# A change to a kernel

A Trainium2 kernel in raw Bass. Each change is traced through the code before it is run; then its result is given, and at the end why.

## The kernel

This version passes the check below. Parts that the changes do not touch are left out, as marked.

~~~python
from contextlib import ExitStack
import numpy as np
import concourse.bass as bass
from concourse import mybir
F32 = mybir.dt.float32
BF16 = mybir.dt.bfloat16
I32 = mybir.dt.int32
U32 = mybir.dt.uint32
U8 = mybir.dt.uint8
ALU = mybir.AluOpType
ACT = mybir.ActivationFunctionType
AX = mybir.AxisListType
P = 128
D = 128
B = 4
S = 256
QT = S // P
# ... lines 18 to 27 left out
    def end(self, name):
        assert self.names[self.turn % len(self.names)] == name, (self.names[self.turn % len(self.names)], name)
        self.turn += 1
        return self.sem, 1
    def done(self, name, turn=0):
        return self.sem, turn * len(self.names) + self.place[name]
# ... lines 34 to 37 left out
def lasting(chip, name, names):
    of = chip.lasting.get(name)
    chip.lasting[name] = Steps(of.sem, names, of.begun + of.turn) if of else Steps(chip.stay.enter_context(chip.nc.semaphore(name)), names)
    return chip.lasting[name]
def fp(handle):
    return handle[tuple(slice(None) for _ in handle.shape)]
def stage_sems(nc, ctx, label):
    return [ctx.enter_context(nc.semaphore(f"{label}_{e}_steps")) for e in ("pe", "dve", "act", "pool")] + \
        [ctx.enter_context(nc.semaphore(f"{label}_loads"))]
# ... lines 47 to 50 left out
        sb = lambda n, s: ctx.enter_context(nc.sbuf_tensor(f"{label}_{n}", s, F32))
        self.y = sb("y", [P, QT, D])
        self.stats = sb("stats", [P, QT, 6])
        self.mv = sb("mv", [P, QT, 2])
        self.rstd = sb("rstd", [P, QT])
def tail_dve(nc, eng, chip, t, dve, pool, turn, addend, residual, seq=None, of=""):
# ... lines 57 to 60 left out
        last = nc.vector.bn_stats(t.stats[:, q, :], t.y[:, q, :])
# ... lines 62 to 65 left out
        last = nc.vector.bn_aggr(t.mv[:, q, :], t.stats[:, q, :])
# ... lines 67 to 69 left out
        last = nc.vector.tensor_scalar(chip.x_tok[:, seq, q, :], t.y[:, q, :], t.mv[:, q, 0:1], t.rstd[:, q:q + 1],
                                       ALU.subtract, ALU.mult)
    last.then_inc(*dve.end("normed" + of))
def tail_pool(nc, eng, chip, t, dve, pool, turn, of=""):
# ... lines 74 to 76 left out
    nc.gpsimd.tensor_tensor(fp(t.rstd), fp(t.rstd), chip.neghalf[:, 0:QT], ALU.pow).then_inc(*pool.end("rstd" + of))
# ... lines 78 to 80 left out
        last = nc.vector.bn_stats(t.stats[:, q, :], t.y[:, q, :])
# ... lines 82 to 86 left out
        last = nc.vector.bn_aggr(t.mv[:, q, :], t.stats[:, q, :])
# ... lines 88 to 91 left out
        last = nc.vector.tensor_scalar(chip.x_tok[:, b, q, :], t.y[:, q, :], t.mv[:, q, 0:1], t.rstd[:, q:q + 1], ALU.subtract, ALU.mult)
# ... lines 93 to 102 left out
class Count:
# ... lines 104 to 106 left out
        self.before, self.by = self.value, by
# ... lines 108 to 111 left out
    def landed(self):
        self.value += 16
        return self.sem, 16
    def of(self, k):
        return self.sem, self.before + self.by * (k + 1)
# ... lines 117 to 121 left out
    def end(self, name):
        assert self.names[self.turn] == name, (self.names[self.turn], name)
        self.turn += 1
        return self.count.one()
    def done(self, name):
        return self.count.of(self.place[name])
def counted(chip, name, by=1):
    if name not in chip.counts:
        chip.counts[name] = Count(chip.stay.enter_context(chip.nc.semaphore(name)))
    return chip.counts[name].begin(by)
def stepped(chip, name, names):
    return Named(counted(chip, name), names)
# ... lines 134 to 136 left out
    def __init__(self, nc, chip, ctx, label, NH, NK, turn_at=None):
        sb = lambda n, s, dt=F32: ctx.enter_context(nc.sbuf_tensor(f"{label}_{n}", s, dt))
# ... lines 139 to 142 left out
        self.last = self.U - 1
# ... lines 144 to 158 left out
        self.headed, self.inverted, self.attended = count("headed"), count("inverted"), count("attended")
# ... lines 160 to 163 left out
        self.slots = (B - 1) * G + self.close_at + 3
# ... lines 165 to 173 left out
        self.order = [self.misc[at] for at in sorted(self.misc)]
# ... lines 175 to 188 left out
    for at in range(0, P, STRIP):
# ... lines 190 to 203 left out
        for at in range(0, P, STRIP):
            eng.dma_start(h.k[at:at + h.hd, :, b, :], k1[at:at + STRIP, i, n * h.NK:(n + 1) * h.NK]).then_inc(*h.heads_in[b].landed())
def strips_shift(sp, h, between=None):
# ... lines 207 to 224 left out
        last = nc.scalar.activation(keys, fp(chip.ones).unsqueeze(1).to_broadcast([P, h.G, 512]), ACT.Copy)
    last.then_inc(*h.padded_k.one())
def strips_pe(nc, eng, chip, h, vhead, v_ready, mask=None, early=None, late=None, ahead={}):
    ps = chip.ps
# ... lines 229 to 309 left out
    for slot in range(h.slots):
        for u in range(h.U):
# ... lines 312 to 327 left out
            if (slot, u) in h.misc:
# ... lines 329 to 332 left out
                kind, b, m = job
# ... lines 334 to 336 left out
def strips_act(nc, eng, chip, h, attT=None):
    ps = chip.ps
    for slot in range(h.slots):
# ... lines 340 to 360 left out
def strips_dve(nc, eng, chip, h, c, heads_of, addend, late=None):
    ps = chip.ps
    def maxima(t, u):
# ... lines 364 to 411 left out
    for slot in range(h.slots):
        for u in range(h.U):
            if h.here(slot):
                maxima(slot, u)
            if (slot, u) in h.misc:
                kind, b, m = h.misc[slot, u]
# ... lines 418 to 429 left out
        h.added, self.stats, self.var = count("added"), count("stats"), count("var")
        self.raised, self.rstd, self.normed = count("raised"), count("rstd"), count("normed")
# ... lines 432 to 438 left out
        last = nc.tensor.transpose(chip.ps[:, MISC, qt * P:(qt + 1) * P], att[:, qt, :], chip.ident[:, :])
# ... lines 440 to 444 left out
        last = nc.tensor.matmul(out, attT[:, b % 2, qt * P:(qt + 1) * P], wo, start=True, stop=bo is None)
# ... lines 446 to 450 left out
        last = nc.tensor.transpose(chip.ps[:, bank, x * P:(x + 1) * P], chip.x_tok[:, PAIR * i + x // QT, x % QT, :], chip.ident[:, :])
# ... lines 452 to 525 left out
def l0_attn(nc, chip):
    with ExitStack() as ctx:
        sb = lambda n, s, dt=F32: ctx.enter_context(nc.sbuf_tensor(f"l0a_{n}", s, dt))
# ... lines 529 to 531 left out
        N = PAIR * S
# ... lines 533 to 538 left out
        ps, w = chip.ps, chip.w
# ... lines 540 to 681 left out
        sb = lambda n, s, dt=F32: ctx.enter_context(nc.sbuf_tensor(f"l3x_{n}", s, dt))
# ... lines 683 to 688 left out
        ps, w = chip.ps, chip.w
# ... lines 690 to 790 left out
        sb = lambda n, s, dt=F32: ctx.enter_context(nc.sbuf_tensor(f"l2a_{n}", s, dt))
        h = Strips(nc, chip, ctx, "l2a", 16, S)
        c = Closing(nc, chip, ctx, "l2a", h)
        pairs, N = range(B // PAIR), PAIR * S
# ... lines 795 to 798 left out
        ps, w = chip.ps, chip.w
# ... lines 800 to 900 left out
def l1_attn(nc, chip):
    with ExitStack() as ctx:
        sb = lambda n, s, dt=F32: ctx.enter_context(nc.sbuf_tensor(f"l1a_{n}", s, dt))
# ... lines 904 to 906 left out
        N = PAIR * S
# ... lines 908 to 917 left out
        ps, w = chip.ps, chip.w
# ... lines 919 to 1091 left out
def l3_attn(nc, chip):
    with ExitStack() as ctx:
        sb = lambda n, s: ctx.enter_context(nc.sbuf_tensor(f"l3a_{n}", s, F32))
        PAIRS, TILES = B // PAIR, PAIR * QT
        N = PAIR * S
        pe_s, dve_s, act_s, pool_s, _ = stage_sems(nc, ctx, "l3a")
        xT, rest = sb("xT", [P, PAIRS, N]), sb("rest", [P, PAIRS, TILES, D])
        low, ex, feature, v = sb("low", [P, PAIRS, 2, N]), sb("ex", [P, PAIRS, 2, N]), sb("feature", [P, PAIRS, 2, N]), sb("v", [P, PAIRS, TILES, D])
        kv, oT, y = sb("kv", [P, PAIRS, PAIR, D]), sb("oT", [P, PAIRS, N]), sb("y", [P, PAIRS, TILES, D])
        stats, mv, rstd = sb("stats", [P, PAIRS, TILES, 6]), sb("mv", [P, PAIRS, TILES, 2]), sb("rstd", [P, PAIRS, TILES])
        ps, w = chip.ps, chip.w
# ... lines 1103 to 1107 left out
        pool = Steps(pool_s, ["rest"] + both("vareps", "rstd"))
        Q, K = 0, 1
# ... lines 1110 to 1194 left out
        def _(eng):
# ... lines 1196 to 1221 left out
            def attended(i):
# ... lines 1223 to 1244 left out
        sb = lambda k, s: ctx.enter_context(nc.sbuf_tensor(f"{label}_{k}", s, F32))
        self.n, self.tiles = n, tiles
        self.m, self.eq, self.best = sb("m", [P, tiles]), sb("eq", [P, tiles, n]), sb("best", [P, tiles])
def pick_steps(p):
    return [p + s for s in ("max", "eq", "cand", "best", "pick")]
# ... lines 1250 to 1280 left out
def l0_ffn(nc, chip):
    E, TILES, AHEAD = 8, B * QT, 3
    with ExitStack() as ctx:
        sb = lambda n, s: ctx.enter_context(nc.sbuf_tensor(f"l0f_{n}", s, F32))
# ... lines 1285 to 1287 left out
        gate, one, two = sb("gate", [P, TILES, E]), sb("one", [P, TILES, E]), sb("two", [P, TILES, E])
        mx, den = sb("mx", [P, TILES]), sb("den", [P, TILES])
        prod = sb("prod", [P, AHEAD, E, D])
        stats, mv, rstd = sb("stats", [P, TILES, 6]), sb("mv", [P, TILES, 2]), sb("rstd", [P, TILES])
        ps, w = chip.ps, chip.w
        each = lambda n, count=TILES: [f"{n}{i}" for i in range(count)]
        order = ["xT0", "xT1", "logits"] + each("experts", AHEAD) + ["gateT0"]
# ... lines 1295 to 1297 left out
        picks = pick_steps("first") + ["rest"] + pick_steps("second")
        closing = {4: ["stats0", "var0"], 5: ["normed0"], 6: ["stats1", "var1"], 7: ["normed1"]}
        order = ["xT0", "gmax", "shift", "den", "rden", "gate"] + picks + ["sel", "kept", "kden", "rkden", "weight"]
# ... lines 1301 to 1306 left out
        logits = ps[:, 6, 0:TILES * E].rearrange("p (t e) -> p t e", e=E)
# ... lines 1308 to 1363 left out
            nc.vector.scalar_tensor_tensor(fp(two), fp(one), -2.0, fp(gate), ALU.mult, ALU.add).then_inc(*dve.end("rest"))
# ... lines 1365 to 1369 left out
            nc.vector.tensor_tensor(fp(gate), fp(gate), fp(one), ALU.mult).then_inc(*dve.end("kept"))
# ... lines 1371 to 1375 left out
            nc.vector.tensor_tensor(fp(gate), fp(gate), wide(den), ALU.mult).then_inc(*dve.end("weight"))
# ... lines 1377 to 1437 left out
def l1_xattn(nc, chip):
    with ExitStack() as ctx:
        sb = lambda n, s: ctx.enter_context(nc.sbuf_tensor(f"l1x_{n}", s, F32))
        pe_s, dve_s, act_s, pool_s, _ = stage_sems(nc, ctx, "l1x")
        xT, qT, rest = sb("xT", [P, B, S]), sb("qT", [P, B, S]), sb("rest", [P, B, QT, D])
# ... lines 1443 to 1445 left out
        y, stats, mv, rstd = sb("y", [P, 2, QT, D]), sb("stats", [P, B, QT, 6]), sb("mv", [P, B, QT, 2]), sb("rstd", [P, B, QT])
        ps, w = chip.ps, chip.w
# ... lines 1448 to 1453 left out
        pool = Steps(pool_s, ["rest"] + [f"{s}{b}" for b in range(B) for s in ("vareps", "rstd")])
# ... lines 1455 to 1507 left out
        def _(eng):
# ... lines 1509 to 1515 left out
            def maxima(b):
# ... lines 1517 to 1648 left out
def l2_xattn(nc, chip):
    with ExitStack() as ctx:
        sb = lambda n, s: ctx.enter_context(nc.sbuf_tensor(f"l2x_{n}", s, F32))
        pe_s, dve_s, act_s, pool_s, _ = stage_sems(nc, ctx, "l2x")
        xT, xw, rest = sb("xT", [P, B, S]), sb("xw", [P, B, S]), sb("rest", [P, B, QT, D])
# ... lines 1654 to 1658 left out
        y, stats, mv, rstd = sb("y", [P, 2, QT, D]), sb("stats", [P, B, QT, 6]), sb("mv", [P, B, QT, 2]), sb("rstd", [P, B, QT])
        ps, w = chip.ps, chip.w
# ... lines 1661 to 1692 left out
        def _(eng):
# ... lines 1694 to 1714 left out
            def attended(b):
# ... lines 1716 to 1841 left out
        def _(eng):
# ... lines 1843 to 1861 left out
            def row(b):
# ... lines 1863 to 1883 left out
            def attended(b):
# ... lines 1885 to 1935 left out
def l0_xattn(nc, chip):
    H, DH, NK = 8, 64, S2 + S
    KT, PAIRS = NK // P, H // 2
    ITEMS, N = PAIRS * QT, B * PAIRS * QT
    with ExitStack() as ctx:
        sb = lambda n, s, dt=F32: ctx.enter_context(nc.sbuf_tensor(f"l0x_{n}", s, dt))
        sem = lambda n: ctx.enter_context(nc.semaphore(f"l0x_{n}"))
        z = sb("z", [P, KT, D])
        zs, zmv, zr = sb("zs", [P, KT, 6]), sb("zmv", [P, KT, 2]), sb("zr", [P, KT])
# ... lines 1945 to 1951 left out
        ys, ymv, yr = sb("ys", [P, QT, 6]), sb("ymv", [P, QT, 2]), sb("yr", [P, QT])
        os, omv, orr = sb("os", [P, QT, 6]), sb("omv", [P, QT, 2]), sb("or", [P, QT])
        ps, w = chip.ps, chip.w
        wq, wkv = w["L0_xattn_w_q"], w["L0_xattn_w_kv"]
        row, masks, rows_set = sem("row"), sem("masks"), sem("rows_set")
# ... lines 1957 to 1964 left out
        kept_s = Steps(sem("kept"), of_b(["kv0", "kv1"] + KINDS))
# ... lines 1966 to 1973 left out
        SET = lambda n: 3 * (n % 2)
# ... lines 1975 to 2015 left out
        def _(eng):
# ... lines 2017 to 2034 left out
            def kept(name, b):
                half = b % 2
# ... lines 2037 to 2051 left out
            def maxima(n):
# ... lines 2053 to 2059 left out
            def attended(n):
# ... lines 2061 to 2180 left out
        def _(eng):
# ... lines 2182 to 2215 left out
            def scores(n):
# ... lines 2217 to 2224 left out
                at, half = SET(n), b % 2
# ... lines 2226 to 2296 left out
    return np.ascontiguousarray(np.concatenate(rows, axis=2).reshape(n * P, -1))
def l2_ffn(nc, chip):
    E, F, T, TILES, N, RING = 8, 512, B * S, B * QT, L2_TILES, 6
    C = F // P
    ROW = 2 * F + C
    with ExitStack() as ctx:
        sb = lambda n, s, dt=F32: ctx.enter_context(nc.sbuf_tensor(f"l2f_{n}", s, dt))
        sem = lambda n: ctx.enter_context(nc.semaphore(f"l2f_{n}"))
        t, k = [Tail(nc, ctx, f"l2f{i}") for i in range(B)], Pick(nc, ctx, "l2f", E, TILES)
        xT = sb("xT", [P, T])
        logits, one = sb("logits", [P, TILES, E]), sb("one", [P, TILES, E])
        oneT = sb("oneT", [E, T])
        offs, at = sb("offs", [P, TILES + 1, E]), sb("at", [P, TILES, E])
        over, tiles = sb("over", [P, E, E]), sb("tiles", [P, E])
        below, first = sb("below", [P, E, E]), sb("first", [P, E])
        slot, sent = sb("slot", [P, TILES]), sb("sent", [P, TILES], U32)
        begun, expert, wanted = sb("begun", [P, N, E]), sb("expert", [P, N]), sb("wanted", [P, N], U32)
        wr = sb("wr", [P, RING, ROW])
        xg, xgT = sb("xg", [P, N, D]), sb("xgT", [P, 2, 4 * P])
        hT, yg = sb("hT", [P, 2, F]), sb("yg", [P, N, D])
        back, kept = sb("back", [P, TILES, D]), sb("kept", [P, TILES, D])
        xs = nc.dram_tensor("l2f_xs", [N * P, D], F32, kind="Internal").ap()
        ys = nc.dram_tensor("l2f_ys", [N * P, D], F32, kind="Internal").ap()
        ps, w = chip.ps, chip.w
        emptied, scattered, stored = [counted(chip, f"slots_{s}", 16) for s in ("emptied", "scattered", "stored")]
        weights_in = [counted(chip, f"l2f_weights{n}", 16) for n in range(RING)]
        rows_in = [counted(chip, f"tile_in{g}", 16) for g in range(len(L2_GROUPS))]
        gathered = [counted(chip, f"gathered{b}", 16) for b in range(B)]
        gpe = lasting(chip, "scores", ["xT0", "xT1", "logits", "counts", "oneT", "b2"])
        gdve = lasting(chip, "maxima", ["xT0", "logits"] + pick_steps("top") + [f"off{i}" for i in range(TILES + 1)]
                       + ["over", "tiles", "below", "first", "moved", "pos", "mine", "slot", "sent", "begun", "expert", "wanted", "kept"])
        gact = lasting(chip, "weights_kept", ["xT1", "oneT"] + [f"xgT{g}" for g in range(len(L2_GROUPS))])
# ... lines 2329 to 2333 left out
        ract, rdve = lasting(chip, "weights", [f"r{j}" for j in range(N)]), lasting(chip, "attended", [f"r{j}" for j in range(N)])
        ydve = lasting(chip, "inverses", [f"y{g}" for g in range(len(L2_GROUPS))])
        dve = Steps(sem("tail_dve"), [n for b in range(B) for n in [f"sum{b}", f"stats{b}", f"var{b}"] + [f"normed{b - 1}"][:b]] + [f"normed{B - 1}"])
        pool = Steps(sem("tail_pool"), [f"{name}{b}" for b in range(B) for name in TAIL_POOL])
        h_bank = lambda j, half: (2 + j % 2, (4, 7)[j % 2])[half]
# ... lines 2339 to 2345 stand in the diff
                    .then_inc(*rows_in[g].landed())
            for g, group in enumerate(L2_GROUPS):
                sp.wait_ge(*ydve.done(f"y{g}"))
                sp.dma_start(ys[group.start * P:group.stop * P, :].rearrange("(i p) d -> p i d", p=P), yg[:, group.start:group.stop, :])\
                    .then_inc(*stored.landed())
        @block.gpsimd
        def _(eng):
            def scatter(q):
                nc.gpsimd.indirect_dma_start(xs, bass.IndirectOffsetOnAxis(ap=sent[:, q:q + 1], axis=0), chip.x_tok[:, q // QT, q % QT, :], None)\
                    .then_inc(*scattered.landed())
            def weights(j):
                if j >= RING:
                    eng.wait_ge(*mpe.done(f"y{j - RING}"))
                nc.gpsimd.indirect_dma_start(wr[:, j % RING, :], None, chip.a["L2_ffn_rows"], bass.IndirectOffsetOnAxis(ap=wanted[:, j:j + 1], axis=0))\
                    .then_inc(*weights_in[j % RING].landed())
            eng.wait_ge(*emptied.of(0))
            eng.wait_ge(*gdve.done("sent"))
# ... lines 2363 to 2370 left out
            eng.wait_ge(*stored.of(len(L2_GROUPS) - 1))
            for q in range(TILES):
                nc.gpsimd.indirect_dma_start(back[:, q, :], None, ys, bass.IndirectOffsetOnAxis(ap=sent[:, q:q + 1], axis=0))\
                    .then_inc(*gathered[q // QT].landed())
# ... lines 2375 to 2377 left out
        def _(eng):
# ... lines 2379 to 2381 left out
            eng.wait_ge(*gpe.done("logits"))
            nc.vector.tensor_tensor(fp(logits), ps[:, 7, 0:TILES * E].rearrange("p (t e) -> p t e", e=E),
                                    w["L2_ffn_bg"].unsqueeze(1).to_broadcast([P, TILES, E]), ALU.add).then_inc(*gdve.end("logits"))
            eng.wait_ge(*gdve.done("logits"))
# ... lines 2386 to 2401 left out
            nc.vector.tensor_reduce(fp(first), fp(below), AX.X, ALU.add).then_inc(*gdve.end("first"))
            eng.wait_ge(*gdve.done("first"))
# ... lines 2404 to 2406 left out
            nc.vector.tensor_tensor(fp(at), ps[:, 7, TILES * E:2 * TILES * E].rearrange("p (i e) -> p i e", e=E), fp(at), ALU.add)\
                .then_inc(*gdve.end("pos"))
            eng.wait_ge(*gdve.done("pos"))
            nc.vector.tensor_tensor(fp(at), fp(at), fp(one), ALU.mult).then_inc(*gdve.end("mine"))
            eng.wait_ge(*gdve.done("mine"))
            nc.vector.tensor_reduce(fp(slot), fp(at), AX.X, ALU.add).then_inc(*gdve.end("slot"))
            eng.wait_ge(*gdve.done("slot"))
            nc.vector.tensor_copy(fp(sent), fp(slot)).then_inc(*gdve.end("sent"))
# ... lines 2415 to 2419 left out
            nc.vector.tensor_scalar(fp(wanted), fp(expert), float(P), tops[:, 72 + N:73 + N], ALU.mult, ALU.add).then_inc(*gdve.end("wanted"))
            for j in range(N):
# ... lines 2422 to 2427 left out
                last.then_inc(*rdve.end(f"r{j}"))
# ... lines 2429 to 2448 left out
        def _(eng):
# ... lines 2450 to 2460 left out
            for j in range(N):
# ... lines 2462 to 2467 left out
                last.then_inc(*ract.end(f"r{j}"))
# ... lines 2469 to 2471 left out
        def _(eng):
            for half in range(2):
# ... lines 2474 to 2476 left out
                last.then_inc(*gpe.end(f"xT{half}"))
# ... lines 2478 to 2483 left out
            last.then_inc(*gpe.end("logits"))
# ... lines 2485 to 2498 left out
            def inner(j):
                if j == 0:
                    eng.wait_ge(*gdve.done("pos"))
# ... lines 2502 to 2504 left out
                if j >= 2:
                    eng.wait_ge(*ract.done(f"r{j - 2}"))
                    eng.wait_ge(*rdve.done(f"r{j - 2}"))
# ... lines 2508 to 2511 left out
            def outer(j):
# ... lines 2513 to 2515 left out
                eng.wait_ge(*ract.done(f"r{j}"))
                eng.wait_ge(*rdve.done(f"r{j}"))
# ... lines 2518 to 2536 left out
L3_CAPACITY = -(-5 * B * S * 2 // (4 * 7))
L3_SLOTS = -(-L3_CAPACITY // P) * P
def l3_ffn(nc, chip):
    E, F, T, TILES = 7, 512, B * S, B * QT
    C, K, N = F // P, L3_SLOTS // P, L3_SLOTS
# ... lines 2542 to 2548 stand in the diff
        m1, ex, den = sb("m1", [P, TILES]), sb("ex", [P, TILES]), sb("den", [P, TILES])
        picks, gates = sb("picks", [P, 2 * TILES, E]), sb("gates", [P, 2, TILES])
# ... lines 2551 to 2576 stand in the diff
        first = lambda r: 2 * C + (r - 1) * C
        names = []
        for g, (r, c, half) in enumerate(work):
            names += [f"ab{g}"] + ([f"acc{g - 2}"] if 2 <= g < first(1) + 2 else []) + ([f"y{r - 1}_{c - 1}"] if r > 1 and c else [])
        names += [f"y{E}_{i}" for i in range(K)]
# ... lines 2582 to 2588 stand in the diff
        written = sem("written")
        wide = lambda g: 512 if work[g][0] == 0 else N
        a = chip.a
# ... lines 2592 to 2611 stand in the diff
            sp.wait_ge(*bdve.done("normed_last"))
            sp.dma_start(batch(B - 1, 1), chip.x_tok[:, B - 1:B, :, :]).then_inc(written, 16)
            sp.wait_ge(written, 32)
        @block.gpsimd
        def _(eng):
            eng.wait_ge(*rdve.done("var"))
            nc.gpsimd.tensor_tensor(fp(zr), zmv[:, :, 1], chip.eps[:, 0:TILES], ALU.add).then_inc(*rpool.end("eps"))
            eng.wait_ge(*rpool.done("eps"))
            nc.gpsimd.tensor_tensor(fp(zr), fp(zr), chip.neghalf[:, 0:TILES], ALU.pow).then_inc(*rpool.end("rstd"))
            nc.gpsimd.memset(fp(run), 0.0).then_inc(*rpool.end("runs"))
            eng.wait_ge(*emptied.of(0))
# ... lines 2623 to 2636 stand in the diff
                nc.gpsimd.tensor_tensor(yroot[:, part], ymv[:, part, 1], chip.eps[:, part], ALU.add).then_inc(*bpool.end("eps" + which))
                eng.wait_ge(*bpool.done("eps" + which))
                nc.gpsimd.tensor_tensor(yroot[:, part], yroot[:, part], chip.neghalf[:, part], ALU.pow).then_inc(*bpool.end("rstd" + which))
        @block.vector
        def _(eng):
            def mixed(g):
                eng.wait_ge(*mact.done(f"silu{g}"))
                r, c, half = work[g]
                if r > 2:
                    eng.wait_ge(*mpe.done(f"y{r - 2}_{K - 1}"))
                elif r == 0 and g >= 2:
# ... lines 2648 to 2653 stand in the diff
            last.then_inc(*rdve.end("stats"))
            eng.wait_ge(*rdve.done("stats"))
# ... lines 2656 to 2664 stand in the diff
            eng.wait_ge(*rpe.done("logits"))
            nc.vector.tensor_copy(fp(lg), ps[:, 4, 0:TILES * E].rearrange("p (t e) -> p t e", e=E)).then_inc(*rdve.end("logits"))
            eng.wait_ge(*rdve.done("logits"))
            one, second = picks[:, 0:TILES, :], picks[:, TILES:2 * TILES, :]
            pick_first(nc, eng, chip, k, rdve, 0, "first", fp(lg), one)
            nc.vector.tensor_copy(fp(m1), fp(k.m)).then_inc(*rdve.end("m1"))
            eng.wait_ge(*rdve.done("m1"))
            nc.vector.scalar_tensor_tensor(fp(two), one, MASKED, fp(lg), ALU.mult, ALU.add).then_inc(*rdve.end("rest"))
            eng.wait_ge(*rdve.done("rest"))
            pick_first(nc, eng, chip, k, rdve, 0, "second", fp(two), second)
            nc.vector.tensor_tensor(fp(ex), fp(k.m), fp(m1), ALU.subtract).then_inc(*rdve.end("gap"))
            def placed(s):
# ... lines 2677 to 2679 left out
                a0, a1 = run[:, 0, s, :, :], run[:, 1, s, :, :]
                eng.wait_ge(*cpe.done(f"counts{s}"))
                eng.wait_ge(*rpool.done("runs"))
                nc.vector.tensor_copy(a0[:, n + 1:2 * n + 1, :], ps[:, bank, S:S + n * E].rearrange("p (i e) -> p i e", e=E)).then_inc(*cdve.end(f"run{s}"))
                for src, dst, step, before, name in ((a0, a1, 1, "run", "two"), (a1, a0, 2, "two", "four"), (a0, a1, 4, "four", "eight")):
                    eng.wait_ge(*cdve.done(f"{before}{s}"))
                    nc.vector.tensor_tensor(dst[:, n:2 * n + 1, :], src[:, n:2 * n + 1, :], src[:, n - step:2 * n + 1 - step, :], ALU.add)\
                        .then_inc(*cdve.end(f"{name}{s}"))
                eng.wait_ge(*cdve.done(f"eight{s}"))
                nc.vector.tensor_tensor(offs[:, at, :], ps[:, bank, 0:n * E].rearrange("p (i e) -> p i e", e=E), a1[:, n:2 * n, :], ALU.add)\
                    .then_inc(*cdve.end(f"pos{s}"))
                eng.wait_ge(*cdve.done(f"pos{s}"))
                if s:
                    nc.vector.tensor_tensor(offs[:, at, :], offs[:, at, :], run[:, 1, 0, 2 * n:2 * n + 1, :].to_broadcast([P, n, E]), ALU.add)\
                        .then_inc(*cdve.end("based1"))
                    eng.wait_ge(*cdve.done("based1"))
                nc.vector.scalar_tensor_tensor(keep[:, at, :], offs[:, at, :], float(L3_CAPACITY), picks[:, at, :], ALU.is_lt, ALU.mult)\
                    .then_inc(*cdve.end(f"keep{s}"))
                eng.wait_ge(*cdve.done(f"keep{s}"))
                nc.vector.scalar_tensor_tensor(offs[:, at, :], offs[:, at, :], float(L3_CAPACITY - 1), w["c_slots"][:, 0:E].unsqueeze(1)
                                               .to_broadcast([P, n, E]), ALU.min, ALU.add).then_inc(*cdve.end(f"row{s}"))
                eng.wait_ge(*cdve.done(f"row{s}"))
                nc.vector.tensor_tensor(offs[:, at, :], offs[:, at, :], picks[:, at, :], ALU.mult).then_inc(*cdve.end(f"mine{s}"))
                eng.wait_ge(*cdve.done(f"mine{s}"))
# ... lines 2704 to 2710 stand in the diff
                eng.wait_ge(*cdve.done(f"away{s}"))
                nc.vector.tensor_scalar(sent[:, at], away[:, at], w["c_slots"][:, E:E + 1], None, ALU.add).then_inc(*cdve.end(f"sent{s}"))
            placed(0)
            mixed(0)
            placed(1)
            mixed(1)
            mixed(2)
            eng.wait_ge(*ract.done("exp"))
            nc.vector.tensor_scalar(fp(den), fp(ex), 1.0, None, ALU.add).then_inc(*rdve.end("den"))
            eng.wait_ge(*rdve.done("den"))
            nc.vector.reciprocal(gates[:, 0, :], fp(den)).then_inc(*rdve.end("gate1"))
            eng.wait_ge(*rdve.done("gate1"))
            nc.vector.tensor_tensor(gates[:, 1, :], fp(ex), gates[:, 0, :], ALU.mult).then_inc(*rdve.end("gates"))
            eng.wait_ge(*rdve.done("gates"))
            nc.vector.tensor_tensor(fp(weight), fp(kept), fp(gates).rearrange("p s t -> p (s t)"), ALU.mult).then_inc(*cdve.end("weight"))
            for g in range(3, n):
                mixed(g)
            nc.vector.tensor_tensor(fp(kepty), ps[:, 6:8, :].rearrange("p a (t d) -> p (a t) d", d=D), x_tiles, ALU.add).then_inc(*bdve.end("kept"))
            eng.wait_ge(*cdve.done("weight"))
# ... lines 2730 to 2742 stand in the diff
                for q in tiles:
                    last = nc.vector.bn_stats(ystats[:, q, :], mixedy[:, q, :])
                last.then_inc(*bdve.end(f"stats{b}"))
                eng.wait_ge(*bdve.done(f"stats{b}"))
                nc.vector.memset(chip.scratch[:, 0:1], 0.0)
# ... lines 2748 to 2750 left out
            for which, part in (("", range(0, TILES - QT)), ("_last", range(TILES - QT, TILES))):
                eng.wait_ge(*bpool.done("rstd" + which))
                for q in part:
                    last = nc.vector.tensor_scalar(x_tiles[:, q, :], mixedy[:, q, :], ymv[:, q, 0:1], yroot[:, q:q + 1], ALU.subtract, ALU.mult)
                last.then_inc(*bdve.end("normed" + which))
        @block.scalar
        def _(eng):
            def rows(r):
                eng.wait_ge(*mpe.done(f"y{r}_{K - 1}"))
                nc.scalar.activation(yg[:, r - 1, :], ps[:, 5, 0:K * D], ACT.Copy).then_inc(*yact.end(f"y{r}"))
            def turned(r):
                eng.wait_ge(*tpe.done(f"xT{r}"))
                nc.scalar.activation(hx[:, r % 2, :], ps[:, 4, 0:N], ACT.Identity, bias=w["L3_ffn_ln_b"], scale=w["L3_ffn_ln_g"])\
# ... lines 2764 to 2769 stand in the diff
                if r == 1 and c == 0:
                    turned(1)
                eng.wait_ge(*mpe.done(f"ab{g}"))
                if g >= 2:
                    eng.wait_ge(*mdve.done(f"mid{g - 2}"))
# ... lines 2775 to 2779 left out
            rows(E)
        @block.tensor
        def _(eng):
            for half in range(2):
                nc.tensor.matmul(ps[:, 6 + half, :], chip.zeros[0:1, 0:P], chip.ones[0:1, 0:512], start=True, stop=False)
# ... lines 2785 to 2791 stand in the diff
                    eng.wait_ge(*rdve.done("hT0"))
                if q == 4:
                    eng.wait_ge(*ract.done("hT1"))
                last = nc.tensor.matmul(ps[:, 4, q * E:(q + 1) * E], hT[:, q * P:(q + 1) * P], w["L3_ffn_Wr"], start=True, stop=True)
            last.then_inc(*rpe.end("logits"))
            for s, pick in enumerate(("firstpick", "secondpick")):
                eng.wait_ge(*rdve.done(pick))
                if s == 0:
                    eng.wait_ge(*ract.done("hT1"))
                flat = picks[:, s * TILES:(s + 1) * TILES, :].rearrange("p i e -> p (i e)")
                nc.tensor.matmul(ps[:, (5, 4)[s], 0:TILES * E], w["c_before"], flat, start=True, stop=True)
                nc.tensor.matmul(ps[:, (5, 4)[s], S:S + TILES * E], chip.ones[:, 0:P], flat, start=True, stop=True).then_inc(*cpe.end(f"counts{s}"))
            def turn(r):
                eng.wait_ge(*loaded[r].of(3))
                if r == 1:
                    eng.wait_ge(*cdve.done("pos1"))
# ... lines 2808 to 2814 stand in the diff
                if g == 0:
                    eng.wait_ge(*loaded[0].of(2))
                if r and c == 0:
                    eng.wait_ge(*tact.done(f"hx{r}"))
                if g >= 2:
                    eng.wait_ge(*mdve.done(f"mid{g - 2}"))
                moving = hx[:, r % 2, :] if r else hT[:, half * 512:(half + 1) * 512]
                nc.tensor.matmul(ps[:, g % 2, 0:wide(g)], w1[:, r, c * P:(c + 1) * P], moving, start=True, stop=True)
                nc.tensor.matmul(ps[:, 2 + g % 2, 0:wide(g)], w3[:, r, c * P:(c + 1) * P], moving, start=True, stop=True).then_inc(*mpe.end(f"ab{g}"))
            def outer(g):
                r, c, half = work[g]
                eng.wait_ge(*mdve.done(f"mid{g}"))
                for i in range(512 // P):
                    last = nc.tensor.matmul(ps[:, 6 + half, i * D:(i + 1) * D], mid[:, g % 2, i * P:(i + 1) * P], w2[:, 0, c, :],
                                            start=False, stop=c == C - 1 and i == 512 // P - 1)
                last.then_inc(*mpe.end(f"acc{g}"))
            def rows(r, i):
                if i == 0:
                    eng.wait_ge(*mdve.done(f"mid{first(r) + C - 1}"))
                if r == 1:
                    eng.wait_ge(*cdve.done("pos0"))
                elif i == 0:
                    eng.wait_ge(*yact.done(f"y{r - 1}"))
# ... lines 2838 to 2841 left out
            for g, (r, c, half) in enumerate(work):
                if g == first(1):
                    eng.wait_ge(*cdve.done("pos1"))
# ... lines 2845 to 2855 left out
FFN_LAYERS, FFN_HEADS, FFN_DH, FFN_IN = 6, 16, 64, 341
# ... lines 2857 to 2860 left out
def l1_ffn_constants():
    f = np.float32
    half = np.arange(0, FFN_DH, 2, dtype=f)
# ... lines 2864 to 2988 left out
FED = {"y1": (3, 1), "mean": (3, 1), "var": (2, 1), "spread": (2, 1), "gate0": (4, 0), "gate1": (5, 0), "gate2": (5, 1),
# ... lines 2990 to 2998 left out
def fed(chip, name, n=P):
    bank, half = FED[name]
    return chip.ps[0:n, bank, half * S:(half + 1) * S]
def l1_ffn_layers(nc, chip, f):
    H, DH, L = FFN_HEADS, FFN_DH, FFN_LAYERS
    with ExitStack() as ctx:
# ... lines 3005 to 3020 left out
        sem = lambda n: ctx.enter_context(nc.semaphore(f"l1fb_{n}"))
# ... lines 3022 to 3101 left out
def l1_ffn_run(eng, plan, lead, step):
    def body(u):
        for name in plan:
            kind = name.rstrip("0123456789'")
# ... lines 3106 to 3130 left out
def l1_ffn_dve(nc, eng, chip, f, w):
# ... lines 3132 to 3166 left out
    def maxima(x, c):
# ... lines 3168 to 3173 left out
    def attended(x, c):
# ... lines 3175 to 3212 left out
def l1_ffn_act(nc, eng, chip, f, w):
# ... lines 3214 to 3237 left out
    def kept(x, c):
# ... lines 3239 to 3274 left out
def l1_ffn_pe(nc, eng, chip, f, w):
# ... lines 3276 to 3356 left out
    def weights_turned(x, c):
# ... lines 3358 to 3372 left out
        last.then_inc(*w.T.end(f"T{c}"))
    def attended(x):
        now = x.past(-1)
        eng.wait_ge(*w.kept.done(f"c{BEHIND - 1}", now.t))
# ... lines 3377 to 3401 left out
    def gates(x):
# ... lines 3403 to 3408 left out
        if now.real or now.past(1).real:
            eng.wait_ge(*w.kept.done("c0", now.t))
# ... lines 3411 to 3420 left out
    def out(x):
# ... lines 3422 to 3424 left out
        for i, (at, n) in enumerate(FFN_CHUNKS):
            last = nc.tensor.matmul(fed(chip, "y2"), w.w2[0:n, i, :], w.g[0:n, i, :], start=(i == 0), stop=(i == 2))
        last.then_inc(*w.feed.end("y2"))
    l1_ffn_run(eng, PE_PLAN, {"p": PROJECT, "t": PROJECT, "y": FEED, "mean": FEED, "var": FEED, "spread": FEED, "gate": FEED, "value": FEED},
               {"p": lambda x, u: (projected if u < QK else odd_window)(x, u), "t": turn, "G": values_ready, "B": band, "V": values, "S": scores,
                "T": weights_turned, "y": lambda x, n: attended(x) if n == 1 else out(x), "mean": mean, "var": variance, "spread": spread,
                "gate": gates, "value": chunk_values})
def constants():
    f = np.float32
    pos, feat = np.arange(S, dtype=f)[:, None], np.arange(D)
    freq = (f(1) / np.power(f(0.0001), f(2) * np.arange(2, dtype=f) / f(4)).astype(f)).astype(f)
    ang = (pos * freq[(feat % 4) // 2][None, :]).astype(f)
    sign = np.where(feat % 2 == 0, f(-1), f(1))[None, :]
    turn = np.stack([np.cos(ang), np.sin(ang) * sign]).astype(f)
    by_strip = np.arange(D).reshape(8, STRIPS, 4).transpose(1, 2, 0).reshape(D)
    rope = np.stack([turn * f(0.5), turn])[:, :, :, by_strip].transpose(3, 0, 1, 2)
    heads = (np.arange(P)[:, None] // 8 == np.arange(16)[None, :]).astype(f)
    token, key = np.arange(S)[:, None], np.arange(SEEN)[None, :] + np.arange(S)[:, None] // EDGE * EDGE - EDGE
    band = np.where((key >= 0) & (key <= token) & (key >= token - EDGE), f(0), f(MASKED))
    band = np.ascontiguousarray(band.reshape(QT, P, SEEN).transpose(1, 0, 2))
    lower = (np.arange(8)[None, :] < np.arange(8)[:, None]).astype(f).reshape(1, 64)
# ... lines 3446 to 3452 stand in the diff
LAYER_1 = ("l1_attn", "l1_xattn")
def program(nc, a, out, stages):
    with ExitStack() as ctx:
        sb = lambda n, s, dt=F32: ctx.enter_context(nc.sbuf_tensor(n, s, dt))
        chip = Chip()
        chip.out = out
        chip.a, chip.nc, chip.stay, chip.counts, chip.lasting = a, nc, ctx, {}, {}
        chip.ps = ctx.enter_context(nc.psum_tensor("ps", [P, 8, 512], F32))
        chip.x_tok = sb("x_tok", [P, B, QT, D])
        chip.ctx_tok = sb("ctx_tok", [P, B, CT, D])
        chip.ctxT = sb("ctxT", [P, B, S2])
# ... lines 3464 to 3470 stand in the diff
            (fp(chip.ident), a["c_ident"]),
            (fp(chip.x_tok), a["x"].rearrange("b (t p) d -> p b t d", p=P)),
            (fp(chip.ctx_tok), a["ctx_1024"].rearrange("b (t p) d -> p b t d", p=P)),
        ]
        chip.turned_weights, chip.later_loads = [], []
# ... lines 3476 to 3550 left out
~~~

## The check

Each version is built for the chip and then run in the instruction-level simulator with its race detector on. The run must end, and the outputs must be finite and agree with the reference within bounds. A version can fail by a data race, a semaphore race, a deadlock, NaN or inf, wrong values, a read of memory that it has not written, or a refusal by the build. The simulator fills memory that was never written with NaN and refuses most reads of bytes that still belong to an earlier tile.

## Change 1, to the kernel above

~~~diff
--- before.py
+++ after.py
@@ -2339,7 +2339,7 @@
         block = ctx.enter_context(nc.Block())
         @block.sync
         def _(sp):
-            sp.dma_start(xs.rearrange("(i p) d -> p i d", p=P), chip.zeros[:, :].unsqueeze(1).to_broadcast([P, N, D])).then_inc(*emptied.landed())
+            sp.dma_start(xs.rearrange("(i p) d -> p i d", p=P), chip.zeros[:, 0:D].unsqueeze(1).to_broadcast([P, N, D])).then_inc(*emptied.landed())
             sp.wait_ge(*scattered.of(TILES - 1))
             for g, group in enumerate(L2_GROUPS):
                 sp.dma_start(xg[:, group.start:group.stop, :], xs[group.start * P:group.stop * P, :].rearrange("(i p) d -> p i d", p=P))\
@@ -2542,7 +2542,7 @@
     with ExitStack() as ctx:
         sb = lambda n, s, dt=F32: ctx.enter_context(nc.sbuf_tensor(f"l3f_{n}", s, dt))
         k = Pick(nc, ctx, "l3f", E, TILES)
-        z = sb("z", [P, TILES, D])
+        z, written_to = sb("z", [P, 2, TILES, D + 1]), sb("written_to", [P, E, K], U32)
         zs, zmv, zr = sb("zs", [P, TILES, 6]), sb("zmv", [P, TILES, 2]), sb("zr", [P, TILES])
         hT = sb("hT", [P, T])
         lg, two = sb("lg", [P, TILES, E]), sb("two", [P, TILES, E])
@@ -2551,26 +2551,28 @@
         offs, keep = sb("offs", [P, 2 * TILES, E]), sb("keep", [P, 2 * TILES, E])
         run = sb("run", [P, 2, 2, 2 * TILES + 1, E])
         slot, kept, weight = sb("slot", [P, 2 * TILES]), sb("kept", [P, 2 * TILES]), sb("weight", [P, 2 * TILES])
-        away, sent, home = sb("away", [P, 2 * TILES]), sb("sent", [P, 2 * TILES], U32), sb("home", [P, 2 * TILES], U32)
+        away, sent = sb("away", [P, 2 * TILES]), sb("sent", [P, 2 * TILES], U32)
         w1, w3, w2 = sb("w1", [P, E + 1, F]), sb("w3", [P, E + 1, F]), sb("w2", [P, E + 1, C, D])
-        xg, yg = sb("xg", [P, E, K, D]), sb("yg", [P, E, K * D])
+        xg, yg = sb("xg", [P, E, K, D + 1]), sb("yg", [P, E, K * D])
         hx = sb("hx", [P, 2, N])
         act1, mid, midx = sb("act1", [P, 2, 512]), sb("mid", [P, 2, 512]), sb("midx", [P, 2, C, N])
-        back, kepty, mixedy = sb("back", [P, 2 * TILES, D]), sb("kepty", [P, TILES, D]), sb("mixedy", [P, TILES, D])
+        back, kepty, mixedy = sb("back", [P, 2, TILES, D]), sb("kepty", [P, TILES, D]), sb("mixedy", [P, TILES, D])
         ystats, ymv, yroot = sb("ystats", [P, TILES, 6]), sb("ymv", [P, TILES, 2]), sb("yroot", [P, TILES])
-        xs = nc.dram_tensor("l3f_xs", [E * N, D], F32, kind="Internal").ap()
-        ys = nc.dram_tensor("l3f_ys", [E * N, D], F32, kind="Internal").ap()
+        xs = nc.dram_tensor("l3f_xs", [E * N, D + 1], F32, kind="Internal").ap()
+        ys = nc.dram_tensor("l3f_ys", [1 + 2 * T, D], F32, kind="Internal").ap()
+        ys_tiles = ys[1:1 + 2 * T, :].rearrange("(s i p) d -> p s i d", s=2, p=P)
         ps, w = chip.ps, chip.w
         sem = lambda n: ctx.enter_context(nc.semaphore(f"l3f_{n}"))
         loaded = [counted(chip, f"tile_in{r}", 16) for r in range(E + 1)]
-        emptied, scattered, stored = [counted(chip, f"slots_{s}", 16) for s in ("emptied", "scattered", "stored")]
-        gathered = [counted(chip, f"gathered{b}", 16) for b in range(B)]
+        emptied, scattered, cleared = [counted(chip, f"slots_{s}", 16) for s in ("emptied", "scattered", "stored")]
+        returned = loaded[1:1 + B]
+        sent_home = counted(chip, "gathered0", 16)
         rpe = lasting(chip, "scores", ["zT0", "zT1", "logits"])
-        rdve = lasting(chip, "maxima", ["stats", "var", "z", "hT0", "logits"] + pick_steps("first") + ["m1", "rest"]
+        rdve = lasting(chip, "maxima", ["stats", "var", "numbers", "z", "hT0", "logits"] + pick_steps("first") + ["m1", "rest"]
                        + pick_steps("second") + ["gap", "den", "gate1", "gates"])
-        ract, rpool = stepped(chip, "first_act", ["hT1", "exp"]), stepped(chip, "first_pool", ["eps", "rstd", "runs"])
+        ract, rpool = stepped(chip, "first_act", ["hT1", "twice", "exp"]), stepped(chip, "first_pool", ["eps", "rstd", "runs"])
         cpe = stepped(chip, "first_pe", ["counts0", "counts1"])
-        places = ["run", "two", "four", "eight", "pos", "keep", "row", "mine", "slot", "kept", "home", "away", "sent"]
+        places = ["run", "two", "four", "eight", "pos", "keep", "row", "mine", "slot", "kept", "away", "sent"]
         cdve = stepped(chip, "first_dve", [f"{s}0" for s in places] + [f"{s}1" for s in places[:5] + ["based"] + places[5:]] + ["weight"])
         work = [(0, c, half) for c in range(C) for half in range(2)] + [(r, c, 0) for r in range(1, E + 1) for c in range(C)]
         n = len(work)
@@ -2582,7 +2584,7 @@
         mpe = Steps(sem("main_pe"), names)
         tpe, tact = lasting(chip, "turned", [f"xT{r}" for r in range(1, E + 1)]), lasting(chip, "weights_kept", [f"hx{r}" for r in range(1, E + 1)])
         yact = Steps(sem("rows_act"), [f"y{r}" for r in range(1, E + 1)])
-        mdve = lasting(chip, "attended", [f"mid{g}" for g in range(n)])
+        mdve = lasting(chip, "attended", [m for g, (r, c, half) in enumerate(work) for m in [f"mid{g}"] + [f"written_to{r}"][:r and c == 1]])
         mact = lasting(chip, "weights", [f"silu{g}" for g in range(n)])
         bdve = stepped(chip, "closing_added", ["kept"] + [f"{s}{b}" for b in range(B) for s in ("one", "both", "stats", "var")] + ["normed", "normed_last"])
         bpool = stepped(chip, "closing_rstd", ["eps", "rstd", "eps_last", "rstd_last"])
@@ -2592,20 +2594,22 @@
         block = ctx.enter_context(nc.Block())
         @block.sync
         def _(sp):
-            sp.dma_start(xs.rearrange("(i p) d -> p i d", p=P), chip.zeros[:, :].unsqueeze(1).to_broadcast([P, E * K, D]))\
+            sp.dma_start(xs.rearrange("(i p) d -> p i d", p=P), chip.zeros[:, :].unsqueeze(1).to_broadcast([P, E * K, D + 1]))\
                 .then_inc(*emptied.landed())
             for r in range(E + 1):
                 one_of = lambda m: a[f"L3_ffn_{m}"][r - 1, :, :] if r else a[f"L3_ffn_{m}s"]
                 sp.dma_start(w1[:, r, :], one_of("W1")).then_inc(*loaded[r].landed())
                 sp.dma_start(w3[:, r, :], one_of("W3")).then_inc(*loaded[r].landed())
                 sp.dma_start(w2[:, r, :, :], one_of("W2").rearrange("(c p) d -> p c d", p=P)).then_inc(*loaded[r].landed())
+            for s in range(2):
+                sp.dma_start(ys_tiles[:, s, :, :], chip.zeros[:, 0:D].unsqueeze(1).to_broadcast([P, TILES, D])).then_inc(*cleared.landed())
             sp.wait_ge(*scattered.of(2 * TILES - 1))
             for r in range(1, E + 1):
                 sp.dma_start(xg[:, r - 1, :, :], xs[(r - 1) * N:r * N, :].rearrange("(i p) d -> p i d", p=P)).then_inc(*loaded[r].landed())
-            for r in range(1, E + 1):
-                sp.wait_ge(*yact.done(f"y{r}"))
-                sp.dma_start(ys[(r - 1) * N:r * N, :].rearrange("(i p) d -> p i d", p=P),
-                             yg[:, r - 1, :].rearrange("p (i d) -> p i d", d=D)).then_inc(*stored.landed())
+            sp.wait_ge(*sent_home.of(E * K - 1))
+            for b in range(B):
+                for s in range(2):
+                    sp.dma_start(back[:, s, b * QT:(b + 1) * QT, :], ys_tiles[:, s, b * QT:(b + 1) * QT, :]).then_inc(*returned[b].landed())
             batch = lambda b, n: chip.out[b:b + n, :, :].rearrange("b (t p) d -> p b t d", p=P)
             sp.wait_ge(*bdve.done("normed"))
             sp.dma_start(batch(0, B - 1), chip.x_tok[:, 0:B - 1, :, :]).then_inc(written, 16)
@@ -2623,14 +2627,18 @@
             for i in range(2 * TILES):
                 if i % TILES == 0:
                     eng.wait_ge(*cdve.done(f"sent{i // TILES}"))
-                nc.gpsimd.indirect_dma_start(xs, bass.IndirectOffsetOnAxis(ap=sent[:, i:i + 1], axis=0), z[:, i % TILES, :], None,
+                if i == TILES:
+                    eng.wait_ge(*ract.done("twice"))
+                nc.gpsimd.indirect_dma_start(xs, bass.IndirectOffsetOnAxis(ap=sent[:, i:i + 1], axis=0), z[:, i // TILES, i % TILES, :], None,
                                                 bounds_check=E * N - 1, oob_is_err=False)\
                     .then_inc(*scattered.landed())
-            eng.wait_ge(*stored.of(E - 1))
-            for q in range(TILES):
-                for i in (q, TILES + q):
-                    nc.gpsimd.indirect_dma_start(back[:, i, :], None, ys, bass.IndirectOffsetOnAxis(ap=home[:, i:i + 1], axis=0))\
-                        .then_inc(*gathered[q // QT].landed())
+            eng.wait_ge(*cleared.of(1))
+            for r in range(1, E + 1):
+                eng.wait_ge(*mdve.done(f"written_to{r}"))
+                eng.wait_ge(*yact.done(f"y{r}"))
+                for i in range(K):
+                    nc.gpsimd.indirect_dma_start(ys, bass.IndirectOffsetOnAxis(ap=written_to[:, r - 1, i:i + 1], axis=0),
+                                                 yg[:, r - 1, i * D:(i + 1) * D], None).then_inc(*sent_home.landed())
             early, late = slice(0, TILES - QT), slice(TILES - QT, TILES)
             for part, which in ((early, ""), (late, "_last")):
                 eng.wait_ge(*bdve.done(f"var{(part.stop - 1) // QT}"))
@@ -2648,6 +2656,9 @@
                     eng.wait_ge(*mpe.done(f"acc{g - 2}"))
                 nc.vector.tensor_tensor(midx[:, r % 2, c, :] if r else mid[:, g % 2, :], ps[:, 2 + g % 2, 0:wide(g)], act1[:, g % 2, 0:wide(g)], ALU.mult)\
                     .then_inc(*mdve.end(f"mid{g}"))
+                if r and c == 1:
+                    eng.wait_ge(*loaded[r].of(3))
+                    nc.vector.tensor_copy(written_to[:, r - 1, :], xg[:, r - 1, :, D]).then_inc(*mdve.end(f"written_to{r}"))
             x_tiles = fp(chip.x_tok).rearrange("p b t d -> p (b t) d")
             for q in range(TILES):
                 last = nc.vector.bn_stats(zs[:, q, :], x_tiles[:, q, :])
@@ -2656,9 +2667,10 @@
             for q in range(TILES):
                 last = nc.vector.bn_aggr(zmv[:, q, :], zs[:, q, :])
             last.then_inc(*rdve.end("var"))
+            nc.vector.tensor_copy(z[:, :, :, D], w["c_slots"][:, E + 1:E + 1 + 2 * TILES].rearrange("p (s i) -> p s i", s=2)).then_inc(*rdve.end("numbers"))
             eng.wait_ge(*rpool.done("rstd"))
             for q in range(TILES):
-                last = nc.vector.tensor_scalar(z[:, q, :], x_tiles[:, q, :], zmv[:, q, 0:1], zr[:, q:q + 1], ALU.subtract, ALU.mult)
+                last = nc.vector.tensor_scalar(z[:, 0, q, 0:D], x_tiles[:, q, :], zmv[:, q, 0:1], zr[:, q:q + 1], ALU.subtract, ALU.mult)
             last.then_inc(*rdve.end("z"))
             eng.wait_ge(*rpe.done("zT0"))
             nc.vector.tensor_scalar(hT[:, 0:512], ps[:, 4, :], w["L3_ffn_ln_g"], w["L3_ffn_ln_b"], ALU.mult, ALU.add).then_inc(*rdve.end("hT0"))
@@ -2704,7 +2716,6 @@
                 nc.vector.tensor_reduce(slot[:, at], offs[:, at, :], AX.X, ALU.add).then_inc(*cdve.end(f"slot{s}"))
                 nc.vector.tensor_reduce(kept[:, at], keep[:, at, :], AX.X, ALU.add).then_inc(*cdve.end(f"kept{s}"))
                 eng.wait_ge(*cdve.done(f"slot{s}"))
-                nc.vector.tensor_copy(home[:, at], slot[:, at]).then_inc(*cdve.end(f"home{s}"))
                 eng.wait_ge(*cdve.done(f"kept{s}"))
                 nc.vector.scalar_tensor_tensor(away[:, at], slot[:, at], w["c_slots"][:, E:E + 1], kept[:, at], ALU.subtract, ALU.mult)\
                     .then_inc(*cdve.end(f"away{s}"))
@@ -2730,13 +2741,13 @@
             eng.wait_ge(*bdve.done("kept"))
             for b in range(B):
                 tiles = range(b * QT, b * QT + QT)
-                eng.wait_ge(*gathered[b].of(2 * QT - 1))
+                eng.wait_ge(*returned[b].of(5))
                 for q in tiles:
-                    last = nc.vector.scalar_tensor_tensor(mixedy[:, q, :], back[:, q, :], weight[:, q:q + 1], kepty[:, q, :], ALU.mult, ALU.add)
+                    last = nc.vector.scalar_tensor_tensor(mixedy[:, q, :], back[:, 0, q, :], weight[:, q:q + 1], kepty[:, q, :], ALU.mult, ALU.add)
                 last.then_inc(*bdve.end(f"one{b}"))
                 eng.wait_ge(*bdve.done(f"one{b}"))
                 for q in tiles:
-                    last = nc.vector.scalar_tensor_tensor(mixedy[:, q, :], back[:, TILES + q, :], weight[:, TILES + q:TILES + q + 1],
+                    last = nc.vector.scalar_tensor_tensor(mixedy[:, q, :], back[:, 1, q, :], weight[:, TILES + q:TILES + q + 1],
                                                           mixedy[:, q, :], ALU.mult, ALU.add)
                 last.then_inc(*bdve.end(f"both{b}"))
                 eng.wait_ge(*bdve.done(f"both{b}"))
@@ -2764,6 +2775,7 @@
                     .then_inc(*tact.end(f"hx{r}"))
             eng.wait_ge(*rpe.done("zT1"))
             nc.scalar.activation(hT[:, 512:T], ps[:, 5, :], ACT.Identity, bias=w["L3_ffn_ln_b"], scale=w["L3_ffn_ln_g"]).then_inc(*ract.end("hT1"))
+            nc.scalar.activation(z[:, 1, :, 0:D], z[:, 0, :, 0:D], ACT.Copy).then_inc(*ract.end("twice"))
             eng.wait_ge(*rdve.done("gap"))
             nc.scalar.activation(fp(ex), fp(ex), ACT.Exp).then_inc(*ract.end("exp"))
             for g, (r, c, half) in enumerate(work):
@@ -2785,7 +2797,7 @@
             eng.wait_ge(*rdve.done("z"))
             for half in range(2):
                 for q in range(4):
-                    last = nc.tensor.transpose(ps[:, 4 + half, q * P:(q + 1) * P], z[:, 4 * half + q, :], chip.ident[:, :])
+                    last = nc.tensor.transpose(ps[:, 4 + half, q * P:(q + 1) * P], z[:, 0, 4 * half + q, 0:D], chip.ident[:, :])
                 last.then_inc(*rpe.end(f"zT{half}"))
             for q in range(TILES):
                 if q == 0:
@@ -2808,7 +2820,7 @@
                 if r > 1:
                     eng.wait_ge(*tact.done(f"hx{r - 1}"))
                 for i in range(K):
-                    last = nc.tensor.transpose(ps[:, 4, i * P:(i + 1) * P], xg[:, r - 1, i, :], chip.ident[:, :])
+                    last = nc.tensor.transpose(ps[:, 4, i * P:(i + 1) * P], xg[:, r - 1, i, 0:D], chip.ident[:, :])
                 last.then_inc(*tpe.end(f"xT{r}"))
             def inner(g):
                 r, c, half = work[g]
@@ -3446,7 +3458,8 @@
     tops = np.concatenate([lower, P * np.arange(8, dtype=f)[None], np.arange(L2_TILES, dtype=f)[None]], axis=1)
     tops = np.concatenate([np.tile(tops, (P, 1)), np.arange(P, dtype=f)[:, None] - P], axis=1)
     before = (np.arange(P)[:, None] < np.arange(P)[None, :]).astype(f)
-    slots = np.concatenate([np.tile(np.arange(7, dtype=f) * L3_SLOTS, (P, 1)), 7 * L3_SLOTS + np.arange(P, dtype=f)[:, None]], axis=1)
+    slots = np.concatenate([np.tile(np.arange(7, dtype=f) * L3_SLOTS, (P, 1)), 7 * L3_SLOTS + np.arange(P, dtype=f)[:, None],
+                            P * np.arange(2 * B * QT, dtype=f)[None, :] + np.arange(P, dtype=f)[:, None] + 1], axis=1)
     return {"c_ident": np.eye(P, dtype=f), "c_slots": np.ascontiguousarray(slots), "c_rope": np.ascontiguousarray(rope), "c_heads": heads,
             "c_band": band, "c_tops": np.ascontiguousarray(tops), "c_before": before, "c_rank": np.tile(np.arange(8, 0, -1, dtype=f), (P, 1)),
             **l1_ffn_constants()}
@@ -3464,7 +3477,7 @@
         chip.ident, chip.ident_b = sb("ident", [P, P]), sb("ident_b", [P, P], BF16)
         chip.ones = sb("ones", [P, 512])
         chip.neghalf, chip.eps = sb("neghalf", [P, S]), sb("eps", [P, 8])
-        chip.zeros = sb("zeros", [P, P])
+        chip.zeros = sb("zeros", [P, P + 1])
         chip.scratch = sb("scratch", [P, 8])
         chip.w = {}
         chip.initial_loads = [
~~~

### Trace

1. The diff in order.
   - The `l2_ffn` source becomes `chip.zeros[:, 0:D]`.
   - `z` becomes `[P, 2, TILES, D + 1]`. `written_to` is new and `home` goes. `xg` and `xs` rows get 129 columns.
   - `ys` becomes `[1 + 2 * T, D]`, with the view `ys_tiles`. `back` is reshaped.
   - `cleared` takes the `stored` semaphore. `returned` reuses `loaded[1:5]`, and `sent_home` reuses `gathered0`.
   - Step lists: `numbers`, `twice` and `written_to{r}` are added, `home` is removed.
   - SP clears `ys`, and later loads `back` from it.
   - Pool scatters `yg` into `ys` in place of gathering.
   - DVE writes column D of `z` and copies `xg[:, r - 1, :, D]` to `written_to`. ACT copies `z` half 0 to half 1.
   - PE slices become `0:D`. `c_slots` gains 16 columns. `chip.zeros` gains one.

2. Constants. `L3_CAPACITY` is ceil(10240/28) = 366, so `L3_SLOTS` = 384, K = 3 and E*K = 21. `c_slots` is 7 + 1 + 16 = 24 wide. The copy reads columns 8 to 24, which is 16 values for `[P, 2, 8]`. Their values are 128*i + p + 1, from 1 to 2048. `ys` has 2049 rows, and `ys_tiles` at (p, s, q) is row 1 + 1024s + 128q + p. The numbers match it.

3. Is `z` written before its readers? DVE's order is stats, var, `numbers`, `z`, which agrees with the `rdve` list. PE waits on `rdve.done("z")`, a count that includes `numbers`. ACT waits on `rpe.done("zT1")`, so half 0 is complete before `twice`. `twice` writes columns 0:D of half 1 and `numbers` writes column D, so the bytes are disjoint. Pool waits `sent0` before i = 0, and both `sent1` and `twice` before i = 8. All 129 columns of each half are ready, and the `ract` order hT1, twice, exp agrees with its list.

4. Do steps stay aligned on `mdve`? For r = 0 the slice is `[:0]`. For r > 0 it is `[:False]` or `[:True]`, so one name is added at c = 1. In `mixed(9)`, r = 1 and c = 1, `mid9` ends and then `written_to1`, as listed. The last is r = 7: `mid33`, then `written_to7`. Waits by name follow the new places.

5. Can the new DVE wait block? `loaded[r].of(3)` needs W1, W3, W2 and `xg`. SP issues `xg` after `scattered.of(15)`, whose scatters need `sent1` from `placed(1)`. That precedes `mixed(1)` and every r >= 1 trip. Pool next needs `cleared.of(1)`, which SP issued before it waited on the scatters. SP then needs 21 landings on `sent_home`. Pool needs `yact` through y7, which ACT ends with `rows(E)`, independent of the return loads. DVE waits `returned[b].of(5)` only after all `mixed` calls. No cycle appears.

6. Can reuse of `loaded` satisfy an early wait? `loaded[1]` receives four landings, 64 above its start, then two for b = 0, 96 in all. The last two come only after all of `sent_home`. Pool got there through `written_to1`, which followed DVE's `of(3)`, and through y1, which followed PE's `of(3)`. So neither wait is pending. `cleared` and `sent_home` are awaited only at full totals, 32 and 336 above their starts. Partial DMA counts cannot meet them.

7. Are the return data complete? Both clear DMAs finish before Pool's first scatter into `ys`. `yg` is ready by `yact`, and `written_to` by its own step. SP reads after all 21 scatters. A dropped choice leaves its `ys` row zero, and its weight is zero through `kept`. `back[:, 0, q, :]` and `back[:, 1, q, :]` pair with `weight` columns q and 8 + q. The arithmetic holds.

8. Are the new operands legal? The DVE copies use fp32 SBUF with partitions on dim 0, and the largest index, 2048, is exact in fp32. The ACT copy is SBUF to SBUF. Transposes still have 128 columns. Indices lie in 0..2048, inside `ys`. `z` grows by 4160 B per partition; the whole total cannot be formed from the printed lines. Other users of the widened `chip.zeros`, and its memset, are left out.

9. What is in the number column of a slot no token reached? `emptied` zeroes all 129 columns, so the slot's number is 0 and `written_to` is 0. At most 2048 choices are kept, while there are 2688 slots, so at least 640 entries name `ys` row 0. Slots 366 to 383 of every expert are among them, since kept positions stop below 366. They are partitions 110 to 127 of the i = 2 tile, for every r.

10. Are the writes of row 0 ordered? For each r the i = 2 scatter sends `yg[:, r - 1, 2 * D:3 * D]` with partitions 110 to 127 aimed at row 0. Trip r = 1 writes it, r = 4 writes it again, and so does r = 7. Between trips Pool waits on `written_to{r}` and `yact`, which say nothing about an earlier scatter's landing. The only wait on `sent_home` is SP's total at the end. The Trainium skill's DMA page says two DMAs on the same queue are not ordered in their writes, and that only the completion semaphore orders them; it also asks that scatter indices be unique within one DMA. So row 0 takes write-after-write accesses that nothing orders.

11. Does a line close it? `ys_tiles` begins at row 1, so row 0 is never read and no output value depends on the winner. That closes the value question, but not the overlap. The earlier scatter into `xs` differs: kept choices have distinct rows, and the rest go to 2688 + p, beyond `bounds_check`. The new scatter has no such drop.

12. Weighing. Values, counts, waits and shapes close. The one open place is the shared `ys` row 0, written by at least seven scatters with no wait between them on any schedule. It is harmless to the outputs but is a DRAM overlap of the kind the check names. Whether it is reported depends on the detector comparing the actual rows of indirect writes on one queue. The forecast is a data race, with considerable doubt.

Verdict before the run: it fails with a data race (chance of passing: 48 in 100).

### Result

The version failed with a data race.

~~~text
RaceCondition: Single-core race (core 0)
WRITE(l3f_ys) without proper synchronization with prior op WRITE(l3f_ys) that updates gathered0 to 48, but this WRITE only waited on gathered0 >= 32. Both are SDMA packets (numbered per (queue, engine) ring, over the whole run, in the order their producers registered them): prior is packets on SWDGE queue 0 (qPoolDynamic) engines 0,1,2,3,4,5,6,7,8,9,10,11,12,13,14,15 (#47 on engine 0); current is packets on SWDGE queue 0 (qPoolDynamic) engines 0,1,2,3,4,5,6,7,8,9,10,11,12,13,14,15 (#48 on engine 0): the two DMAs spray these bytes over their engines differently (or the simulator does not know w [cut]
Prior Instruction I-32655 :  PL DMACopy out=[dt.float32@l3f_ys_set:[[128, 2049], [1, 128]]] in=[dt.float32@l3f_yg_set:[[2688, 128], [1, 128]], dt.uint32@l3f_written_to_set:[[21, 128], [1, 1]], R[Pool_last_index_32653]] queue=qPoolDynamic mode=Copy oob_is_err=True cce_op=AluOpType.bypass single_packet=False ant_dge_precooked=False  update:S[gathered0]+=16
Current Instruction I-32658 :  PL DMACopy out=[dt.float32@l3f_ys_set:[[128, 2049], [1, 128]]] in=[dt.float32@l3f_yg_set+128:[[2688, 128], [1, 128]], dt.uint32@l3f_written_to_set+1:[[21, 128], [1, 1]], R[Pool_last_index_32656]] queue=qPoolDynamic mode=Copy oob_is_err=True cce_op=AluOpType.bypass single_packet=False ant_dge_precooked=False  update:S[gathered0]+=16
~~~

## Trying a fix

Steps 9 and 10: empty slots aim at `ys` row 0. The cut message names r = 1, i = 0 (`gathered0` to 48) and i = 1 (waited 32). Empty slots must be dropped, which also removes the repeats within one scatter that added waits would leave.

~~~diff
--- before.py
+++ after.py
@@ -2639,5 +2639,6 @@
                 for i in range(K):
                     nc.gpsimd.indirect_dma_start(ys, bass.IndirectOffsetOnAxis(ap=written_to[:, r - 1, i:i + 1], axis=0),
-                                                 yg[:, r - 1, i * D:(i + 1) * D], None).then_inc(*sent_home.landed())
+                                                 yg[:, r - 1, i * D:(i + 1) * D], None,
+                                                 bounds_check=2 * T, oob_is_err=False).then_inc(*sent_home.landed())
             early, late = slice(0, TILES - QT), slice(TILES - QT, TILES)
             for part, which in ((early, ""), (late, "_last")):
@@ -2659,5 +2660,6 @@
                 if r and c == 1:
                     eng.wait_ge(*loaded[r].of(3))
-                    nc.vector.tensor_copy(written_to[:, r - 1, :], xg[:, r - 1, :, D]).then_inc(*mdve.end(f"written_to{r}"))
+                    nc.vector.tensor_scalar(written_to[:, r - 1, :], xg[:, r - 1, :, D], float(1 + 2 * T), None, ALU.add)\
+                        .then_inc(*mdve.end(f"written_to{r}"))
             x_tiles = fp(chip.x_tok).rearrange("p b t d -> p (b t) d")
             for q in range(TILES):
@@ -3460,5 +3462,5 @@
     before = (np.arange(P)[:, None] < np.arange(P)[None, :]).astype(f)
     slots = np.concatenate([np.tile(np.arange(7, dtype=f) * L3_SLOTS, (P, 1)), 7 * L3_SLOTS + np.arange(P, dtype=f)[:, None],
-                            P * np.arange(2 * B * QT, dtype=f)[None, :] + np.arange(P, dtype=f)[:, None] + 1], axis=1)
+                            P * np.arange(2 * B * QT, dtype=f)[None, :] + np.arange(P, dtype=f)[:, None] - 2 * B * S], axis=1)
     return {"c_ident": np.eye(P, dtype=f), "c_slots": np.ascontiguousarray(slots), "c_rope": np.ascontiguousarray(rope), "c_heads": heads,
             "c_band": band, "c_tops": np.ascontiguousarray(tops), "c_before": before, "c_rank": np.tile(np.arange(8, 0, -1, dtype=f), (P, 1)),
~~~

Numbers now run from -2048 to -1, so adding 2049 gives rows 1 to 2048, each named once, and an empty slot's 0 gives 2049, beyond `bounds_check`. The scatters into `xs` already drop rows this way. All values are exact in fp32, and step, landing and space totals stay. The remaining risk is a second fault that the race hid, in the return loads or the reused semaphores; steps 5 to 7 make that unlikely. Chance of passing: 85 in 100.

The patched version passed the check.

The run shows that the race is gone; the patched version was not run on a chip. It cures the fault: an empty slot is dropped, and no wait is added. The three hunks were tested together only. No part of the change is given up, though `ys` row 0 is now unused. The forecast's "must be dropped" is too strict: a spare row of its own for every empty slot would also end the sharing, though that was not run. The forecast's "each named once" should read at most once, because a dropped choice's row is never named.

## Why change 1 failed

The Trainium skill's DMA page gives the rule: writes of two DMAs on one queue are unordered without a wait on the first one's completion.

Before the change nothing shared a row: SP stored `yg` into a separate block of `ys` for each `r`, and Pool only gathered from it.

Outputs on a chip would not be harmed: `ys_tiles` starts at row 1, so row 0 is never read, and kept choices have distinct rows. That is from the code; not run on a chip.

The trace in hindsight. The forecast was right. Steps 9 and 10 decided it.

Step 8's "The DVE copies use fp32 SBUF" is not exact: `written_to` is `U32`, so that copy converts its fp32 source.

The trace proved the clash through the `i = 2` scatters of different `r`. The reported pair comes earlier, within `r = 1`, with no wait at all between its scatters. For both to name row 0, that expert must have kept fewer than 128 choices; its load is not printed.

The result settles step 12's doubt whether such an overlap on one queue is reported. The patched version still issues these scatters with no wait between them and passed, which points to a comparison of actual rows.

Step 8 also says that the other users of `chip.zeros` are left out, but one is printed, the matmul operand `chip.zeros[0:1, 0:P]`, whose slice the wider tensor does not change; any others, and the memset, are not printed.

To carry over. When a change scatters rows by an index carried with the data, work out which index the empty slots carry; if several DMAs share that row without a completion wait, it is a write race even though nobody reads the row.
